# A change to a kernel

A Trainium2 kernel in raw Bass. Each change is traced through the code before it is run; then its result is given, and at the end why.

## The inputs

From the reference program:

~~~python
kernel_name = 'mk_decoder_postln_d1_seqx_r4_9b294b'
~~~

The reference program's inputs, by name, type and shape:

~~~text
x: float32 [4, 512, 256]
ctx_1024: float32 [4, 512, 256]
mask_Bx1x1xS2_ff0: float32 [4, 1, 1, 512]
L0_attn_Wq: float32 [256, 256]
L0_attn_bq: float32 [256]
L0_attn_Wk: float32 [256, 256]
L0_attn_bk: float32 [256]
L0_attn_Wv: float32 [256, 256]
L0_attn_bv: float32 [256]
L0_attn_Wg: float32 [256, 1]
L0_attn_bg: float32 [1]
L0_xattn_Wq: float32 [256, 256]
L0_xattn_bq: float32 [256]
L0_xattn_Wk: float32 [256, 256]
L0_xattn_bk: float32 [256]
L0_xattn_Wv: float32 [256, 256]
L0_xattn_bv: float32 [256]
L0_xattn_Wo: float32 [256, 256]
L0_xattn_bo: float32 [256]
L0_ffn_clip_x: float32 [1]
L0_ffn_clip_down: float32 [1]
L0_ffn_w_gate: float32 [704, 256]
L0_ffn_w_up: float32 [704, 256]
L0_ffn_w_down: float32 [256, 704]
~~~

## The kernel

This version passes the check below. Parts that the changes do not touch are left out, as marked.

~~~python
import math
from contextlib import ExitStack
import numpy as np
import concourse.bass as bass
from concourse import mybir
F32 = mybir.dt.float32
BF16 = mybir.dt.bfloat16
F16 = mybir.dt.float16
I32 = mybir.dt.int32
I8 = mybir.dt.int8
ALU = mybir.AluOpType
ACT = mybir.ActivationFunctionType
AX = mybir.AxisListType
P = 128
B, S, H = 4, 512, 256
NH, DH = 16, 16
I = 704
HC = H // P
CH = NH // HC
NT = S // P
GH = 4
NG = NH // GH
TG = GH * NT
VC = 32
IT = -(-I // P)
ISZ = [min(P, I - P * i) for i in range(IT)]
PARTS = 3
SPLIT_Q = (0, 1, 2, 0, 1, 0)
SPLIT_K = (2, 1, 0, 1, 0, 0)
SK = len(SPLIT_Q) * DH
SM = SK + PARTS * GH
SILUS = 4
RING = 4
MUL_KT = (0, 2)
DVE_LAG, ACT_LAG, POOL_LAG = 2, 0, 1
DVE_LATE = {"norm": 3, "v": 3, "wo": 3, "lpB": 3}
ACT_LATE = {"middle": 3}
POOL_LATE = {"low": 5, "shift": 0}
NP = 8
QMAX = 127.0
MAGIC = 12582912.0
LN_SHIFT = 43
HEADROOM = 8.0
EPS = 1e-5
NORMS = 2 * B + 1
LOW = -3.0e38
SCALE = 1.0 / math.sqrt(DH)
FT = B * S // P
TC = B * S // 512
STACK_DMAS = 2 * PARTS
def place(what, part):
    return PARTS - 1 - part if what == "k" else part
class Step:
    def __init__(self, p1, shift, p2, fetch, stacks):
        self.p1, self.shift, self.p2, self.fetch, self.stacks = p1, shift, p2, fetch, stacks
        self.items = [[] for _ in range(TG)]
    def exp_at(self, i):
        n = self.p2 if i < TG // 2 else self.shift
        return None if n is None else (n, (i + TG // 2) % TG)
def expand(task):
    what, rest = task[0], task[1:]
    if what in ("q", "k"):
        jobs = [task] if len(rest) == 3 else [(what, *rest, c) for c in range(HC)]
        return jobs
    if what == "v":
        return [(what, *rest, i) for i in range(NT // 2)]
    if what == "gate":
        return [("gate", *rest, 0), ("gates", *rest), ("diagonals", *rest), ("gate", *rest, 1), ("reach", *rest)]
    if what == "pens":
        return [("pen", rest[0], t, k) for t in rest[1] for k in range(PEN_OPS)]
    if what == "lpB":
        return [("lpB", *rest, kt) for kt in range(NT)]
    if what == "residual":
        return [("x1sum", *rest, t) for t in range(NT)] + [("x1stats", *rest, t) for t in range(NT)]
    if what == "ln1":
        return [("x1", *rest, t) for t in range(NT)] + [("x1T", *rest, c) for c in range(HC)]
    if what == "wo":
        return [("c2T", *rest, c) for c in range(HC)] \
            + [("wo", *rest, i) for i in range(NT // 2)] \
            + [("x2stats", *rest, t) for t in range(NT)]
    if what == "ln2" and rest[0] == B - 1:
        return [job for half in range(2) for job in
                [("x2", *rest, t) for t in range(2 * half, 2 * half + 2)] + [("last_x2max", half)]]
    if what == "ln2":
        return [("x2", *rest, t) for t in range(NT)] + [("x2max", *rest)]
    if what == "wprep":
        jobs = [("wscale", *rest)]
        if rest[0] < 2:
            return jobs + [("wround", *rest, it) for it in range(IT)] + [("wturn", *rest, c) for c in range(HC)]
        return jobs + [("wround", *rest, c) for c in range(HC)] + [("wturn", *rest, i) for i in range(3)]
    return [task]
QK_APART = 4
QUIET_SLOTS = (0, 1, 4, 5, 8, 9, 12, 13)
LONG_SLOTS = (1, 5, 9, 13)
def long_job(job):
    return job[0] in ("q", "k", "v", "wo") or job[0] == "gate" and job[2] == 0
def make_plan():
# ... lines 98 to 101 left out
    steps = []
    def add(group=None, tasks=(), at=(), fetch=(), stacks=None):
        p1 = None if group is None else groups.index(group)
        last = steps[-1] if steps else None
        if stacks is None:
            stacks = [p1 + 1] if p1 is not None and p1 + 1 < len(groups) else []
        s = Step(p1, last and last.p1, last and last.shift, list(fetch), list(stacks))
        if s.shift is not None:
            at = [(0, ("shift", s.shift)), (3, ("m", s.shift))] + list(at)
        if s.p2 is not None:
            at = [(10, ("last_context", s.p2)), (10, ("oT", s.p2)), (15, ("norm", s.p2))] + list(at)
        for slot, job in at:
            s.items[slot].append(job)
        for lo, hi, task in tasks:
            jobs, after = expand(task), lo
            for k, job in enumerate(jobs):
                slot = max(after, min(hi, lo + k * (hi - lo + 1) // len(jobs)))
                if job[0] in BANK_JOBS:
                    near = [i for i in (LONG_SLOTS if long_job(job) else QUIET_SLOTS)
                            if slot <= i <= slot + 1 and not any(j[0] in BANK_JOBS for j in s.items[i])]
                    slot = near[0] if near else slot
                    after = min(slot + (QK_APART if job[0] in ("q", "k") else 1), TG - 1)
                s.items[slot].append(job)
                if job[0] in ("q", "k"):
                    s.items[slot] += [("middle", *job), ("low", *job)]
        for slot in range(1, TG):
            if any(job[0] in BANK_JOBS for job in s.items[slot - 1]):
                continue
            s.items[slot - 1] += [("half", *job) for job in s.items[slot] if long_job(job)]
        steps.append(s)
    gate_prep, up_prep = expand(("wprep", 0)), expand(("wprep", 1))
    add(("s", 0, 0), stacks=[2, 3], fetch=[("xT", 1)],
        at=[(12, ("lpB", 0, 0)), (12, ("ln", 0)), (15, ("lpB", 0, 2))],
        tasks=[(1, 4, ("v", "s", 0)), (0, 9, ("pens", 0, (2, 3)))])
    add(("s", 0, 1), stacks=[], fetch=[("keys", 0), ("cT", 0)], at=[(2, ("lpB", 0, 1)), (5, ("lpB", 0, 3))],
        tasks=[(6, 9, ("gate", 1)), (5, 15, ("q", "s", 1)), (10, 15, ("pens", 1, (0,)))])
    add(("s", 0, 2), stacks=[], fetch=[("queries", 0), ("xres", 0)], tasks=[(1, 11, ("k", "s", 1)), (0, 15, ("pens", 1, (1,)))])
    add(("s", 0, 3), fetch=[("mask", 0), ("xres", 1)], tasks=[(0, 13, ("pens", 1, (2,)))])
    add(("s", 1, 0), at=[(15, ("ln", 1))], fetch=[("masks", 1), ("xT", 2)],
        tasks=[(1, 11, ("k", "c", 0)), (8, 14, ("v", "c", 0)), (0, 11, ("pens", 1, (3,)))])
    add(("s", 1, 1), at=[(1, ("lpB", 1, 0)), (4, ("lpB", 1, 1)), (5, ("v", "s", 1, 0)), (9, ("lpB", 1, 2)), (12, ("lpB", 1, 3))])
    add(("s", 1, 2), at=[(1, ("v", "s", 1, 1))], tasks=[(1, 5, ("residual", 0)), (8, 12, ("ln1", 0)), (3, 13, ("gate", 2))])
    add(("s", 1, 3), at=[(15, ("mask_col",))], tasks=[(1, 6, ("q", "c", 0)), (7, 8, ("mask", 0)), (2, 13, ("pens", 2, (0,)))])
    last_tile = expand(("pens", 2, (3,)))
    add(("c", 0, 0), fetch=[("cT", 1)], tasks=[(0, 15, ("pens", 2, (1,)))])
    add(("c", 0, 1), tasks=[(2, 13, ("q", "s", 2)), (0, 15, ("pens", 2, (2,)))])
    add(("c", 0, 2), at=[(3 * k, job) for k, job in enumerate(last_tile[:3])],
        tasks=[(0, 10, ("k", "s", 2)), (8, 15, ("residual", 1))])
# ... lines 150 to 169 left out
    add(("c", B - 1, 0), at=[(2 + 3 * k, job) for k, job in enumerate(up_prep[0:4])], fetch=[("weights", 2)])
    add(("c", B - 1, 1), at=[(5, ("v", "c", B - 1, 0))] + [(2 + 3 * k, job) for k, job in enumerate(up_prep[4:])])
    add(("c", B - 1, 2), at=[(1, ("v", "c", B - 1, 1))], tasks=[(4, 13, ("wo", B - 2))])
    add(("c", B - 1, 3), tasks=[(4, 12, ("ln2", B - 2))])
    add(at=[(5, ("c2T", B - 1, 0)), (9, ("first_half", B - 1))], tasks=[(2, 15, ("wprep", 2))])
    add(at=[(2, ("sigmoids",)), (15, ("first_half_of", B - 1, 2))])
    add(at=[(0, ("c2T", B - 1, 1)), (0, ("first_half_of", B - 1, 3)), (1, ("second_half", B - 1))]
        + [(2, (what, B - 1, t)) for t in range(NT) for what in ("last_x1", "x2stats")],
        tasks=[(4, 4, ("ln2", B - 1))])
    return groups, steps
PEN_OPS = 7
PROLOGUE = [("gate", 0, 0), ("gates", 0), ("diagonals", 0)] \
    + [("q", "s", 0, 0), ("middle", "q", "s", 0, 0), ("low", "q", "s", 0, 0),
       ("gate", 0, 1), ("reach", 0),
       ("k", "s", 0, 0), ("middle", "k", "s", 0, 0), ("low", "k", "s", 0, 0),
       ("q", "s", 0, 1), ("middle", "q", "s", 0, 1), ("low", "q", "s", 0, 1),
       ("k", "s", 0, 1), ("middle", "k", "s", 0, 1), ("low", "k", "s", 0, 1)] \
    + [("own_rows", r) for r in range(1, RING)] + expand(("pens", 0, range(NT // 2)))
BANK_JOBS = ("q", "k", "v", "gate", "lpB", "x1T", "c2T", "wo", "wturn", "m", "norm")
def every_job(steps):
    return PROLOGUE + [job for s in steps for slot in s.items for job in slot]
def decoder_layer(nc, a, out):
    groups, steps = make_plan()
    every = every_job(steps)
    every_set = set(every)
    unit = {job: n for n, job in enumerate(j for j in every if j[0] in BANK_JOBS)}
    qk_at = {job: n for n, job in enumerate(j for j in every if j[0] in ("q", "k"))}
    def last_self(b):
        return groups.index(("s", b, NG - 1))
    def last_cross(b):
        return groups.index(("c", b, NG - 1))
    with ExitStack() as whole:
        def sem(name):
            return whole.enter_context(nc.semaphore(name))
        ps = whole.enter_context(nc.psum_tensor("ps", [P, 8, 512], F32))
        MAX_BANKS, EXP_BANKS, PV_BANK, SIDE_BANKS = (0, 1, 2), (3, 4), 5, (6, 7)
        AHEAD = len(MAX_BANKS)
        DRAIN_T, DRAIN_BANKS, WO_BANKS = TG * (len(groups) - 2) + TG // 2, (3, 4, 0), (1, 2, 0, 3)
        def exp_bank(T):
            return EXP_BANKS[T % len(EXP_BANKS)] if T < DRAIN_T else DRAIN_BANKS[(T - DRAIN_T) % len(DRAIN_BANKS)]
        def left_bank(T):
            if T < DRAIN_T + len(EXP_BANKS):
                return T + 1 - len(EXP_BANKS)
            return T + 1 - len(DRAIN_BANKS) if T >= DRAIN_T + len(DRAIN_BANKS) else 0
        parts_d = {(x, w): nc.dram_tensor(f"parts_{x}{w}", (B, HC, PARTS, DH, CH, S), BF16, kind="Internal").ap()
                   for x in "qk" for w in "sc"}
        def sb(name, shape, dt, ctx=whole):
            return ctx.enter_context(nc.sbuf_tensor(name, shape, dt))
# ... lines 218 to 220 left out
        ones_f = sb("ones_f", [P, P], F32)
# ... lines 222 to 239 left out
        att = ExitStack()
        W = {n: sb("w_" + n, [P, HC, H], F32, att) for n in ("qs", "ks", "vs", "qc", "kc", "vc", "o")}
# ... lines 242 to 246 left out
        dist = sb("dist", [P, 2 * S - P], I32, att)
        neg_abs = sb("neg_abs", [P, 2 * S - P], F32, att)
        mask_row0 = sb("mask_row0", [P, S], F32, att)
        mask_col = sb("mask_col", [P, B, NT], F32, att)
        QS = sb("QS", [P, RING, GH, S], BF16, att)
        KS = sb("KS", [P, RING, GH, S], BF16, att)
        xT = sb("xT", [P, 2, HC, S], F32, att)
        cT = sb("cT", [P, HC, S], F32, att)
        proj = sb("proj", [P, 2, S], F32, att)
        rest = sb("rest", [P, S], F32, att)
        parts = sb("parts", [P, 2, PARTS, S], BF16, att)
        z_row = sb("z_row", [P, S], F32, att)
        z_col = sb("z_col", [P, NT], F32, att)
        w_col = sb("w_col", [P, NT], F32, att)
        reach = sb("reach", [P, NT], F32, att)
        pen = sb("pen", [P, NT, S], F32, att)
        pen_a = sb("pen_a", [P, S], F32, att)
        pen_b = sb("pen_b", [P, S], F32, att)
        lp = sb("lp", [P, NT, S], F32, att)
# ... lines 266 to 268 left out
        V = {w: sb("v_" + w, [P, NT, NH, VC], F32, att) for w in "sc"}
# ... lines 270 to 273 left out
        own_rows = sb("own_rows", [VC, GH], BF16, att)
# ... lines 275 to 304 left out
        consts = sem("consts_made")
# ... lines 306 to 308 left out
        parts_made = [sem("parts_made0"), sem("parts_made1")]
# ... lines 310 to 313 left out
        rest_made = sem("rest_made")
        middle_made = sem("middle_parts_made")
# ... lines 316 to 368 left out
        def bank(u):
            return ps[:, SIDE_BANKS[u % 2], :]
        def bank_bf(u):
            return bank(u).bitcast(BF16)
        def before(eng, u):
            if u >= 2:
                eng.wait_ge(side_free[u % 2], u // 2)
        def full(eng, u):
            eng.wait_ge(side_full[u % 2], u // 2 + 1)
        def used(eng, *units):
            for bank_no in (0, 1):
                mine = [u // 2 + 1 for u in units if u % 2 == bank_no]
                if mine:
                    eng.wait_ge(side_free[bank_no], max(mine))
        def strip(t):
            return neg_abs[:, (NT - 1 - t) * P:(NT - 1 - t) * P + S]
        def norms_of(kind, b):
            return [unit[("norm", groups.index((kind, b, g)))] for g in range(NG)]
        log_kt = [kt for kt in range(NT) if kt not in MUL_KT]
        def by_kt(x):
            return x[:, :, :].rearrange("p t (k n) -> p t k n", k=NT)[:, :, log_kt[0]::2, :]
        def logs(b, kt):
            return len(log_kt) * b + log_kt.index(kt) + 1
        def multiplied(n, kt):
            before_n = sum(k == "s" for k, _, _ in groups[:n])
            return GH * (len(MUL_KT) * before_n + MUL_KT.index(kt) + 1)
        slots = [(s, i) for s in steps for i in range(TG)]
        def slots_behind(lag, late):
            lags = sorted({lag, *late.values()}, reverse=True)
            for k in range(len(slots) + lags[0]):
                s, i = slots[k] if k < len(slots) else (None, None)
                jobs = []
                for behind in lags:
                    if 0 <= k - behind < len(slots):
                        then, at = slots[k - behind]
                        jobs += [job for job in then.items[at] if late.get(job[0], lag) == behind]
                yield s, i, jobs
        def units_of(t):
            return [unit[job] for job in expand(t) if job in unit]
        def mask_row(b):
            return mask_rest[:, b - 1, :] if b else mask_row0[:, :]
        def by_pool(n):
            return n % 5 in (1, 3) and n < IT * TC - 2
        def pools(n):
            return sum(by_pool(i) for i in range(n))
        def hidden(eng, n):
            if by_pool(n):
                eng.wait_ge(h_pool_made, pools(n + 1))
            else:
                eng.wait_ge(h_made, n + 1 - pools(n + 1))
        block = whole.enter_context(nc.Block())
        @block.sync
        def _(sp):
            def rows(w):
                return w.rearrange("(c p) n -> p c n", p=P)
            for what, pairs in (("gate", [(xT[:, 0, :, :], rows(a["xT"][0])), (wg[:, :], a["Wg"]), (bg[:, :], a["bg"])]),
# ... lines 425 to 429 left out
            def store_parts(jobs):
                for job in jobs:
                    if job[0] == "low":
                        what, kind, b, c = job[1:]
                        w = qk_at[job[1:]]
                        sp.wait_ge(parts_made[w % 2], w // 2 + 1)
                        sp.dma_start(parts_d[(what, kind)][b, c].rearrange("a d h n -> (d h) a n"),
                                     parts[:, w % 2, :, :]).then_inc(parts_stored[w % 2], 16)
            def stored(x, n):
                kind, b, g = groups[n]
                w = qk_at[(x, kind, b, g // 2)]
                sp.wait_ge(parts_stored[w % 2], 16 * (w // 2 + 1))
            def load_keys(n):
                kind, b, g = groups[n]
                slot, h = n % RING, GH * (g % 2)
                stored("k", n)
                if n >= RING:
                    sp.wait_ge(exp_scores, TG * (n - RING + 1))
                k_rows = parts_d[("k", kind)][b, g // 2, :, :, h:h + GH, :].rearrange("a d h n -> (a d) h n")
                for lo, hi in ((0, 3), (3, 5), (5, 6)):
                    sp.dma_start(KS[lo * DH:hi * DH, slot, :, :], k_rows[(PARTS - hi + lo) * DH:PARTS * DH, :, :])\
                        .then_inc(stack_loaded[slot], 16)
            def load_queries(n):
                kind, b, g = groups[n]
                slot, h = n % RING, GH * (g % 2)
                stored("q", n)
                q_rows = parts_d[("q", kind)][b, g // 2, :, :, h:h + GH, :].rearrange("a d h n -> (a d) h n")
                for lo, hi in ((0, 3), (3, 5), (5, 6)):
                    sp.dma_start(QS[lo * DH:hi * DH, slot, :, :], q_rows[0:(hi - lo) * DH, :, :])\
                        .then_inc(stack_loaded[slot], 16)
            def load_stack(n):
                load_keys(n)
                load_queries(n)
            first = [job for job in PROLOGUE if job[-1] == 0]
            store_parts(first)
            load_stack(0)
            store_parts([job for job in PROLOGUE if job not in first])
            load_stack(1)
            def load_shift(n):
                used(sp, unit[("m", n)])
                sp.dma_start(QS[SK:SM, n % RING, :, :], mT[:, :].unsqueeze(1).broadcast_to((PARTS * GH, GH, S)))\
                    .then_inc(shift_loaded, 16)
            def load_weight(n):
                src = a[("w_gate", "w_up", "w_down")[n]]
                if n == 2:
                    for c in range(HC):
                        sp.dma_start(w_raws[2][:, c * I:(c + 1) * I], src[c * P:(c + 1) * P, :])\
                            .then_inc(w_loaded[n], 16)
                else:
                    sp.dma_start(w_raw[n][:, 0:IT - 1, :], rows(src[0:P * (IT - 1), :])).then_inc(w_loaded[n], 16)
                    sp.dma_start(w_raw[n][0:ISZ[-1], IT - 1, :], src[P * (IT - 1):I, :]).then_inc(w_loaded[n], 16)
            def fetch(what, b):
                if what == "xT":
                    if b >= 2:
                        used(sp, *units_of(("v", "s", b - 2)))
                    sp.dma_start(xT[:, b % 2, :, :], rows(a["xT"][b])).then_inc(loaded["xT"], 16)
                elif what == "cT":
                    if b:
                        used(sp, *units_of(("v", "c", b - 1)))
                    sp.dma_start(cT[:, :, :], rows(a["cT"][b])).then_inc(loaded["cT"], 16)
                elif what == "xres":
                    if b >= 2:
# ... lines 492 to 550 left out
        def _(pool):
            g = nc.gpsimd
            made = 0
            def const(ins):
                nonlocal made
                made += 1
                ins.then_inc(consts, 1)
                pool.wait_ge(consts, made)
            const(g.memset(ones_f[:, :], 1.0))
            const(g.memset(minus_half[:, :], -0.5))
# ... lines 561 to 575 left out
            def inverse_deviation(first=0, last=NT - 1):
                nonlocal norms
                norms += 1
                pool.wait_ge(var_made, norms)
                k, tiles = norms % 2, slice(first, last + 1)
                link(g.tensor_scalar(rstd[:, k, tiles], mv[:, k, tiles, 1], EPS, None, ALU.add))
                g.tensor_tensor(rstd[:, k, tiles], rstd[:, k, tiles], minus_half[:, tiles], ALU.pow).then_inc(rstd_made, 1)
            def link(ins):
                nonlocal chain
                chain += 1
                ins.then_inc(pool_step, 1)
                pool.wait_ge(pool_step, chain)
            def multiply(n, i):
                T = TG * n + i
                kt = i // GH
                if groups[n][2] == 0 and i % GH == 0:
                    used(pool, unit[("lpB", groups[n][1], kt)])
                pool.wait_ge(exp_done, T + 1)
                g.tensor_tensor(probs[:, T % NP, :], probs[:, T % NP, :], penT[:, MUL_KT.index(kt), :], ALU.mult)\
                    .then_inc(pen_applied, 1)
            def shift(n):
                pool.wait_ge(max_done, TG * (n + 1))
                if n:
                    full(pool, unit[("m", n - 1)])
                m = mx[:, n % 2, :, :]
                link(g.tensor_scalar(mrest[:, :, :], m, -1.0, HEADROOM if groups[n][0] == "s" else 0.0, ALU.mult, ALU.add))
                link(g.tensor_copy(mparts[:, :, 0, :], mrest[:, :, :]))
                link(g.tensor_tensor(mrest[:, :, :], mrest[:, :, :], mparts[:, :, 0, :], ALU.subtract))
                link(g.tensor_copy(mparts[:, :, 1, :], mrest[:, :, :]))
                g.tensor_tensor(mparts[:, :, 2, :], mrest[:, :, :], mparts[:, :, 1, :], ALU.subtract)\
                    .then_inc(shift_made, 1)
            def do(job):
                if job[0] == "shift":
                    shift(job[1])
                elif job[0] in ("q", "k"):
                    w = qk_at[job]
                    used(pool, unit[job])
                    if w:
                        pool.wait_ge(parts_made[(w - 1) % 2], (w - 1) // 2 + 1)
                    g.tensor_tensor(rest[:, :], proj[:, w % 2, :], parts[:, w % 2, place(job[0], 0), :], ALU.subtract)\
                        .then_inc(rest_made, 1)
                elif job[0] == "low":
                    w = qk_at[job[1:]]
                    pool.wait_ge(middle_made, w + 1)
                    g.tensor_tensor(parts[:, w % 2, place(job[1], 2), :], rest[:, :],
                                    parts[:, w % 2, place(job[1], 1), :], ALU.subtract)\
                        .then_inc(parts_made[w % 2], 1)
                elif job[0] == "x2stats" and job[1] == B - 1:
                    if job[2] % 2:
                        inverse_deviation(job[2] - 1, job[2])
                elif job[0] in ("x1stats", "x2stats") and job[2] == NT - 1:
                    inverse_deviation()
                elif job[0] == "x1bias":
                    used(pool, *[unit[("x1T", job[1], c)] for c in range(HC)])
                    pool.wait_ge(loaded["queries"], 16 * 3)
                    rows = x1[:, job[1] % 2, :, :]
                    g.tensor_tensor(rows, rows, bias_o[:, :].unsqueeze(1).broadcast_to((P, NT, H)), ALU.add)\
                        .then_inc(x1_biased, 1)
            for job in PROLOGUE:
                do(job)
            for s, i, items in slots_behind(POOL_LAG, POOL_LATE):
                e = s and s.exp_at(i)
                if e and groups[e[0]][0] == "s" and e[1] // GH in MUL_KT:
                    multiply(*e)
                for job in items:
                    do(job)
            for n in range(IT * TC):
                if by_pool(n):
                    it, tc, m, k = n // TC, n % TC, ISZ[n // TC], pools(n)
# ... lines 645 to 660 left out
        def _(act):
            s_ = nc.scalar
            def copy_out(dst, src, u):
                return s_.activation(dst, src, ACT.Copy).then_inc(side_free[u % 2], 1)
            def do(job):
                what, u = job[0], unit.get(job)
                if u is not None and what not in ("v", "wo", "norm") and job != ("wturn", 2, 2):
                    full(act, u)
                if what in ("q", "k"):
# ... lines 670 to 673 left out
                    if w >= 2:
                        act.wait_ge(parts_made[w % 2], w // 2)
                        act.wait_ge(parts_stored[w % 2], 16 * (w // 2))
                    for dst in (proj[:, w % 2, :], parts[:, w % 2, place(what, 0), :]):
                        ins = s_.activation(dst, bank(u), ACT.Identity, bias=bias_qk[:, col, c:c + 1],
                                            scale=SCALE if what == "q" else 1.0)
                    ins.then_inc(side_free[u % 2], 1)
                elif what == "middle":
                    w = qk_at[job[1:]]
                    act.wait_ge(rest_made, w + 1)
                    s_.activation(parts[:, w % 2, place(job[1], 1), :], rest[:, :], ACT.Copy).then_inc(middle_made, 1)
                elif what == "gate":
                    b, i = job[1:]
                    if b:
                        act.wait_ge(pen_made, b)
                    if i == 0:
                        s_.activation(z_col[:, :], bank(u)[:, 0:NT], ACT.Exp, bias=bg[:, :], scale=-1.0)\
                            .then_inc(side_free[u % 2], 1)
                    else:
                        copy_out(z_row[:, :], bank(u), u)
                elif what == "reach":
                    if job[1]:
                        act.wait_ge(pen_made, job[1])
                    act.wait_ge(gates_made, job[1] + 1)
                    s_.activation(reach[:, :], w_col[:, :], ACT.Exp, scale=math.log(S - 2.0)).then_inc(reach_exp, 1)
                elif what == "own_rows":
                    s_.activation(KS[SK:SK + VC, job[1], :, :], own_rows[:, :].unsqueeze(2).broadcast_to((VC, GH, S)),
                                  ACT.Copy).then_inc(own_rows_made, 1)
                elif what == "ln":
                    b = job[1]
                    act.wait_ge(pen_made, b + 1)
                    if b:
                        used(act, *units_of(("lpB", b - 1))[2:])
                    s_.activation(by_kt(lp), by_kt(pen), ACT.Ln, scale=2.0 ** LN_SHIFT).then_inc(lp_made, 1)
                elif what == "lpB":
                    b, kt = job[1:]
# ... lines 710 to 717 left out
                    else:
                        s_.activation(lpT_hi[:, log_kt.index(kt), :], bank(u), ACT.Copy).then_inc(lp_hi_made, 1)
                elif what == "x1T":
                    copy_out(x1T[:, job[2], :], bank(u), u)
# ... lines 722 to 728 left out
                elif what == "oT":
                    n = job[1]
                    act.wait_ge(pv_done, NT * (n + 1))
                    if n:
                        full(act, unit[("norm", n - 1)])
                    s_.activation(oT[:, :], ps[:, PV_BANK, :], ACT.Copy).then_inc(o_copied, 1)
                elif what == "sigmoids":
                    act.wait_ge(loaded["masks"], 16 * 2)
                    s_.activation(sig[:, :], clips[:, :], ACT.Exp, scale=-1.0).then_inc(f_exp, 1)
                elif what == "wturn":
                    n, i = job[1:]
# ... lines 740 to 746 left out
            def exponential(n, i):
                kind, b, g = groups[n]
                T = TG * n + i
                act.wait_ge(exp_scores, T + 1)
                if i % GH == 0 and T >= NP:
                    act.wait_ge(pv_done, (T - NP) // GH + 1)
                if kind == "c" and i == 0:
                    act.wait_ge(mask_col_made, 1)
                bias = mask_col[:, b, i // GH:i // GH + 1] if kind == "c" else 0.0
                s_.activation(probs[:, T % NP, :], ps[:, exp_bank(T), :], ACT.Exp, bias=bias)\
                    .then_inc(exp_done, 1)
            s_.preload_act_table_set("natural_log_exp_and_others")
            act.wait_ge(consts, 5 + PARTS)
            do(("own_rows", 0))
            act.wait_ge(gate_ready, 1)
# ... lines 762 to 769 left out
            act.wait_ge(f_exp, 1)
            s_.activation(table_call[:, :], clips[:, :], ACT.Silu).then_inc(table_ready, 1)
            def take_x(c):
                act.wait_ge(xq_turned, c + 1)
                s_.activation(xqT[:, :, c * 512:(c + 1) * 512],
                              ps[:, 4 + c, :].bitcast(BF16).rearrange("p (c n) -> p c n", c=HC), ACT.Copy)\
                    .then_inc(xqT_made, 1)
# ... lines 777 to 793 left out
            def rounded(tc, which):
                for lo, hi in which:
                    m, cols = ISZ[lo], slice(tc * 512, (tc + 1) * 512)
                    s_.activation(h_clip[0:m, lo:hi, cols], h_all[0:m, lo:hi, cols], ACT.Copy, scale=scal[0:m, 8:9])\
                        .then_inc(h_rounded, 1)
            def integers(tc, which, made):
                for i, (lo, hi) in enumerate(which):
                    m, cols = ISZ[lo], slice(tc * 512, (tc + 1) * 512)
                    act.wait_ge(h_rounded, made + i + 1)
                    s_.activation(h_int[0:m, lo:hi, cols], h_clip[0:m, lo:hi, cols], ACT.Copy).then_inc(h_ints, 1)
            act.wait_ge(h_scale_made, 1)
            rounded(0, H_GROUPS[1:])
# ... lines 806 to 818 left out
        def _(dve):
# ... lines 820 to 822 left out
            def leave(ins):
                nonlocal chain
                chain += 1
                ins.then_inc(dve_step, 1)
            def settle():
                nonlocal settled
                if settled < chain:
                    dve.wait_ge(dve_step, chain)
                    settled = chain
            def link(ins):
                leave(ins)
                settle()
            def row_max(n, i):
                kind, b, g = groups[n]
                j, t = i // NT, i % NT
                dve.wait_ge(max_scores, TG * n + i + 1)
                if kind == "s":
                    v.tensor_reduce(mx[:, n % 2, t, j:j + 1], ps[:, MAX_BANKS[(TG * n + i) % AHEAD], :], AX.X, ALU.max)\
                        .then_inc(max_done, 1)
                    return
                v.tensor_tensor_reduce(out=unused[:, (TG * n + i) % AHEAD, :], in0=ps[:, MAX_BANKS[(TG * n + i) % AHEAD], :],
                                       in1=mask_row(b),
                                       scale=1.0, scalar=LOW, op0=ALU.add, op1=ALU.max,
                                       accum_out=mx[:, n % 2, t, j:j + 1]).then_inc(max_done, 1)
            def normalise(n):
                kind, b, g = groups[n]
                u = unit[("norm", n)]
                full(dve, u)
                if n:
                    used(dve, unit[("norm", n - 1)])
                o = bank(u).rearrange("p (t j d) -> p t j d", t=NT, j=GH)
                link(v.reciprocal(rsum[:, :, :], o[:, :, :, DH]))
                v.tensor_tensor(
                    ctxt[kind][:, :, GH * DH * g:GH * DH * (g + 1)].rearrange("p t (j d) -> p t j d", j=GH),
                    o[:, :, :, 0:DH], rsum[:, :, :].unsqueeze(3).broadcast_to((P, NT, GH, DH)), ALU.mult)\
                    .then_inc(side_free[u % 2], 1)
            def statistics(src, t, first=0, last=NT - 1):
                ins = v.bn_stats(stats[:, t, :], src[:, t, :])
                if t == last:
                    link(ins)
                    k = (norms[0] + 1) % 2
                    norms[0] += 1
                    for i in range(first, last + 1):
                        ins = v.bn_aggr(mv[:, k, i, :], stats[:, i, :])
                    ins.then_inc(var_made, 1)
            def normal(dst, src, t, done):
                if t == 0:
                    dve.wait_ge(rstd_made, norms[0])
                k = norms[0] % 2
                ins = v.tensor_scalar(dst, src, mv[:, k, t, 0:1], rstd[:, k, t:t + 1], ALU.subtract, ALU.mult)
                if t == NT - 1:
                    ins.then_inc(done, 1)
            def round_to(dst, src, inverse):
                link(v.tensor_scalar(dst, src, inverse, -QMAX - 1.0, ALU.mult, ALU.max))
                return v.tensor_scalar(dst, dst, QMAX, MAGIC, ALU.min, ALU.add)
# ... lines 878 to 923 left out
            def round_weight(n, i):
# ... lines 925 to 938 left out
                if i == (IT if n < 2 else HC) - 1:
                    ins.then_inc(w_quantised, 1)
            def do(job):
                what, u = job[0], unit.get(job)
                if what in ("pen", "x1stats", "gates", "diagonals"):
# ... lines 944 to 950 left out
                elif what == "diagonals":
                    if job[1] == 0:
                        dve.wait_ge(consts, 7 + PARTS)
                    for t in range(NT):
                        ins = v.tensor_scalar(pen_a[:, t * P:(t + 1) * P], ident_f[:, :], z_col[:, t:t + 1], None,
                                              ALU.mult)
                    ins.then_inc(diagonals_made, 1)
                elif what == "reach":
                    dve.wait_ge(reach_exp, job[1] + 1)
                    v.tensor_scalar(reach[:, :], reach[:, :], 2.0, None, ALU.add).then_inc(reach_made, 1)
                elif what == "mask_col":
                    dve.wait_ge(loaded["masks"], 16 * 2)
# ... lines 963 to 968 left out
                elif what == "v":
                    w, b, i = job[1:]
                    full(dve, u)
                    if b == 0:
                        dve.wait_ge(consts, N_CONSTS)
                        dve.wait_ge(loaded["v" if w == "s" else "keys"], 16 * (2 if w == "s" else 3))
                    if b:
# ... lines 976 to 1003 left out
                elif what == "mask":
                    dve.wait_ge(loaded[f"mask{job[1]}"], 16)
                    rows = mask_rest[:, :, :] if job[1] else mask_row0[:, :]
                    v.tensor_scalar(rows, rows, -1000000000.0, None, ALU.mult).then_inc(mask_made, 1)
                    dve.wait_ge(mask_made, job[1] + 1)
                elif what == "wo":
# ... lines 1010 to 1039 left out
                elif what == "last_x2max":
# ... lines 1041 to 1043 left out
                    v.tensor_reduce(amax[:, B - 1 + half:B + half], x2[:, tiles, :], AX.XY, ALU.max,
                                    apply_absolute_value=True).then_inc(x2_max, 1)
                elif what == "x2":
                    b, t = job[1:]
                    normal(x2[:, NT * b + t, :], x1[:, b % 2, t, :], t, x2_made)
                elif what == "x2max":
                    b = job[1]
                    dve.wait_ge(x2_made, b + 1)
                    v.tensor_reduce(amax[:, b:b + 1], x2[:, NT * b:NT * b + NT, :], AX.XY, ALU.max,
                                    apply_absolute_value=True).then_inc(x2_max, 1)
                elif what == "wscale":
                    weight_scales(job[1])
                elif what == "wround":
                    round_weight(*job[1:])
                elif job == ("wturn", 2, 2):
                    full(dve, u)
                    v.tensor_copy(down_row[:, :], bank(u)[:, 0:H]).then_inc(side_free[u % 2], 1)
            dve.wait_ge(consts, 4)
            link(v.tensor_copy(neg_abs[:, :], dist[:, :]))
            link(v.scalar_tensor_tensor(neg_abs[:, :], neg_abs[:, :], -1.0, neg_abs[:, :], ALU.mult, ALU.min))
            dve.wait_ge(loaded["gate"], 16 * 3)
            v.tensor_scalar(bg[:, :], bg[:, :], -1.0, None, ALU.mult).then_inc(gate_ready, 1)
            dve.wait_ge(loaded["qk"], 16 * 3)
            v.tensor_scalar(bias_qk[:, 0:3:2, :], bias_qk[:, 0:3:2, :], SCALE, None, ALU.mult).then_inc(biases, 1)
            for job in PROLOGUE:
                do(job)
            v.memset(amax[:, :], 0.0)
            v.memset(w_scale[:, :], 1.0)
            for s, i, items in slots_behind(DVE_LAG, DVE_LATE):
                if s is not None and s.p1 is not None:
                    row_max(s.p1, i)
                for job in items:
                    do(job)
            def whole_max(cols, which, dst):
                v.tensor_reduce(scal[:, 0:1], amax[:, cols], AX.X, ALU.max).then_inc(f_top, 1)
                dve.wait_ge(f_bank, 2 * which + 1)
                link(v.tensor_reduce(scal[0:1, 2:3], ps[0:1, 6, 0:P], AX.X, ALU.max))
                v.tensor_scalar(scal[0:1, 3:4], scal[0:1, 2:3], sig[0:1, which:which + 1], 1.0 / QMAX,
                                ALU.mult, ALU.mult).then_inc(f_top, 1)
                dve.wait_ge(f_bank, 2 * which + 2)
                leave(v.tensor_copy(scal[:, dst:dst + 1], ps[:, 7, 0:1]))
                link(v.reciprocal(scal[:, dst + 1:dst + 2], ps[:, 7, 0:1]))
# ... lines 1086 to 1088 left out
            def quantise_x(c):
                rows = slice(c * NT, (c + 1) * NT)
                link(v.tensor_scalar(x_clip[:, rows, :], x2[:, rows, :], scal[:, 6:7], None, ALU.mult))
                v.tensor_copy(xq[:, rows, :], x_clip[:, rows, :]).then_inc(xq_made, 1)
            quantise_x(0)
            v.tensor_scalar(f_scale[:, :], w_scale[:, 0:2 * IT], scal[:, 5:6], None, ALU.mult).then_inc(scales_made, 1)
# ... lines 1095 to 1097 left out
            def hidden_max(k):
                it, tc, m = 2 * k // TC, 2 * k % TC, ISZ[2 * k // TC]
                hidden(dve, 2 * k)
                hidden(dve, 2 * k + 1)
                v.tensor_reduce(amax[0:m, IT + k:IT + k + 1], h_all[0:m, it, tc * 512:(tc + 2) * 512], AX.X, ALU.max,
                                apply_absolute_value=True).then_inc(h_maxima, 1)
            for n in range(IT * TC):
                it, tc, m = n // TC, n % TC, ISZ[n // TC]
# ... lines 1106 to 1116 left out
            def integers(tc, which):
                cols = slice(tc * 512, (tc + 1) * 512)
                for lo, hi in which:
                    m = ISZ[lo]
                    leave(v.tensor_scalar(h_clip[0:m, lo:hi, cols], h_all[0:m, lo:hi, cols], scal[0:m, 8:9], None, ALU.mult))
                settle()
                for lo, hi in which:
                    m = ISZ[lo]
                    v.tensor_copy(h_int[0:m, lo:hi, cols], h_clip[0:m, lo:hi, cols]).then_inc(h_ints_by_vector, 1)
            def scale_rows(tc):
                dve.wait_ge(down_full, tc + 1)
                o = ps[:, 0:NT, 0:H] if tc == 0 \
                    else ps[:, DOWN_BANKS[tc]:DOWN_BANKS[tc] + 2, :].rearrange("p a (b n) -> p (a b) n", b=2)
                return v.tensor_tensor(y[:, tc, :, :], o, out_row[:, :].unsqueeze(1).broadcast_to((P, NT, H)), ALU.mult)
            def row_statistics(tc):
                link(v.tensor_tensor(y[:, tc, :, :], y[:, tc, :, :], x2[:, NT * tc:NT * tc + NT, :], ALU.add))
                if tc:
                    dve.wait_ge(var_made, NORMS + tc)
                if tc >= 2:
                    dve.wait_ge(y_made, tc - 1)
                for t in range(NT):
                    statistics(y[:, tc, :, :], t)
# ... lines 1139 to 1165 left out
        def _(pe):
            mm, tr = nc.tensor.matmul, nc.tensor.transpose
            def do(job):
                half = job[0] == "half"
                if half:
# ... lines 1171 to 1175 left out
                if what in ("q", "k"):
# ... lines 1177 to 1186 left out
                    else:
                        pe.wait_ge(loaded["xT"], 16 * b)
                    for k in halves:
                        ins = mm(bank(u), W[what + kind][:, k, c * P:(c + 1) * P], src[:, k, :],
# ... lines 1191 to 1198 left out
                elif what == "gate":
                    b, i = job[1:]
                    if b and i == 0:
                        pe.wait_ge(loaded["xT"], 16 * b)
                    if i == 0:
                        for t in [t for h in halves for t in range(h * NT // 2, (h + 1) * NT // 2)]:
# ... lines 1205 to 1276 left out
            def turn(u, tiles):
                for i, x in enumerate(tiles):
                    ins = tr(bank(u)[:, i * P:(i + 1) * P], x, ident_f[:, :])
                ins.then_inc(side_full[u % 2], 1)
            def products(u, i, src, w, halves):
                for tt in halves:
                    for k in range(HC):
                        ins = mm(bank(u)[:, tt * H:(tt + 1) * H], src[:, k, (2 * i + tt) * P:(2 * i + tt + 1) * P],
                                 w[:, k, :], start=k == 0, stop=k == HC - 1)
                if 1 in halves:
                    ins.then_inc(side_full[u % 2], 1)
            def max_tile(n, i):
                j, t, slot = i // NT, i % NT, n % RING
                if i == 0:
                    pe.wait_ge(stack_loaded[slot], 16 * STACK_DMAS * (n // RING + 1))
                if TG * n + i >= AHEAD:
                    pe.wait_ge(max_done, TG * n + i + 1 - AHEAD)
                mm(ps[:, MAX_BANKS[(TG * n + i) % AHEAD], :], QS[0:SK, slot, j, t * P:(t + 1) * P], KS[0:SK, slot, j, :],
                   start=True, stop=True).then_inc(max_scores, 1)
            def exp_tile(n, i):
                kind, b, g = groups[n]
                kt, j, slot, T = i // GH, i % GH, n % RING, TG * n + i
                if i == 0:
                    pe.wait_ge(shift_loaded, 16 * (n + 1))
                    if n < RING:
                        pe.wait_ge(own_rows_made, n + 1)
                logged = kind == "s" and kt not in MUL_KT
                if logged and g == 0 and j == 0:
                    used(pe, unit[("lpB", b, kt)])
                if left_bank(T) > 0:
                    pe.wait_ge(exp_done, left_bank(T))
                elif T >= DRAIN_T:
                    pe.wait_ge(max_done, TG * len(groups))
                o = ps[:, exp_bank(T), :]
                ins = mm(o, KS[0:SM, slot, j, kt * P:(kt + 1) * P], QS[0:SM, slot, j, :],
                         start=True, stop=not logged)
                if logged:
                    k = log_kt.index(kt)
                    mm(o, ident_h[:, :], lpT_hi[:, k, :], start=False, stop=False)
                    ins = mm(o, ident_h[:, :], lpT_lo[:, k, :], start=False, stop=True)
                ins.then_inc(exp_scores, 1)
            def context(n, kt):
                kind, b, g = groups[n]
                if kt == 0:
                    if n:
                        pe.wait_ge(o_copied, n)
                used(pe, unit[("v", kind, b, kt // 2)])
                T = TG * n + GH * kt
                if kind == "s" and kt in MUL_KT:
                    pe.wait_ge(pen_applied, multiplied(n, kt))
                else:
                    pe.wait_ge(exp_done, T + GH)
                for j in range(GH):
                    ins = mm(ps[VC * j:VC * (j + 1), PV_BANK, :], V[kind][:, kt, GH * g + j, :],
                             probs[:, (T + j) % NP, :], start=kt == 0, stop=kt == NT - 1)
                ins.then_inc(pv_done, 1)
            pe.wait_ge(loaded["gate"], 16 * 3)
            for job in PROLOGUE:
                do(job)
            pe.wait_ge(loaded["v"], 16 * 2)
            pe.wait_ge(consts, N_CONSTS)
            for i in range(AHEAD):
                max_tile(0, i)
            for s in steps:
                for i in range(TG):
                    if s.p1 is not None and TG * s.p1 + i + AHEAD < TG * len(groups):
                        max_tile(s.p1 + (i + AHEAD) // TG, (i + AHEAD) % TG)
                    e = s.exp_at(i)
                    if e:
                        exp_tile(*e)
                        if e[1] % GH == 2 and e[1] > GH:
                            context(e[0], e[1] // GH - 1)
                    for job in s.items[i]:
                        do(job)
            def move_max(which):
                pe.wait_ge(f_top, 2 * which + 1)
                tr(ps[0:1, 6, 0:P], scal[:, 0:1], ident_f[:, :]).then_inc(f_bank, 1)
                pe.wait_ge(f_top, 2 * which + 2)
                mm(ps[:, 7, 0:1], ones_f[0:1, :], scal[0:1, 3:4], start=True, stop=True).then_inc(f_bank, 1)
            move_max(0)
            def turn_x(n):
                pe.wait_ge(xq_made, n + 1)
                for c in range(HC):
                    for t in range(NT):
                        o = (c * NT + t) * P
                        ins = tr(ps[:, 4 + n, :].bitcast(BF16)[:, o:o + P], xq[:, n * NT + t, c * P:(c + 1) * P],
                                 ident_b[:, :])
                ins.then_inc(xq_turned, 1)
# ... lines 1365 to 1410 left out
DOWN_BANKS = (0, 4, 6, 0)
H_GROUPS = ((0, 3), (3, IT - 1), (IT - 1, IT))
N_CONSTS = 12 + PARTS
def kernel(**inputs):
# ... lines 1415 to 1420 left out
    def by_dim(w):
        return w.reshape(*w.shape[:-1], HC, CH, DH).swapaxes(-1, -2).reshape(w.shape)
    def on_rows(w):
        return np.broadcast_to(w, (P, w.shape[-1]))
    def by_partition(w):
        return w.reshape(-1, P).T
# ... lines 1427 to 1442 left out
    for name, v in arrays.items():
        v = np.ascontiguousarray(v)
        sent[f"in_{name}"] = v
        args[name] = nc.dram_tensor(f"in_{name}", v.shape, mybir.dt.from_np(v.dtype), kind="ExternalInput").ap()
    out = nc.dram_tensor("out", (B * S, H), F32, kind="ExternalOutput").ap()
# ... lines 1448 to 1451 left out
~~~

## The check

Each version is built for the chip and then run in the instruction-level simulator with its race detector on. The run must end, and the outputs must be finite and agree with the reference within bounds. A version can fail by a data race, a semaphore race, a deadlock, NaN or inf, wrong values, a read of memory that it has not written, or a refusal by the build. The simulator fills memory that was never written with NaN and refuses most reads of bytes that still belong to an earlier tile. The race detector takes semaphore waits and drains, with what follows from them, as order. Queue order serves between TensorE's matmuls and transposes, except in the row-tile case below; on another engine it does not order a compute instruction's write after an earlier compute instruction's read, whatever the distance. It also counts as data races, when nothing orders them, two engines on one PSUM bank and 32-partition quadrant, reads included; two matmuls from different row tiles of one tiling mode into one bank and quadrant; and two Pool instructions in which different Q7 cores both read or both write the same 16 partitions, the cores being counted from each operand's start partition. A wait on an engine's compute instruction covers its earlier compute instructions. Most reads of SBUF or PSUM bytes last written under another tensor's name are refused, padding included.

## Change 1, to the kernel above

~~~diff
--- before.py
+++ after.py
@@ -131,8 +131,9 @@
         steps.append(s)
     gate_prep, up_prep = expand(("wprep", 0)), expand(("wprep", 1))
     add(("s", 0, 0), stacks=[2, 3], fetch=[("xT", 1)],
-        at=[(12, ("lpB", 0, 0)), (12, ("ln", 0)), (15, ("lpB", 0, 2))],
-        tasks=[(1, 4, ("v", "s", 0)), (0, 9, ("pens", 0, (2, 3)))])
+        at=[(k // 2, job) for k, job in enumerate(expand(("pens", 0, range(NT)))[FIRST_PENS:])]
+        + [(12, ("lpB", 0, 0)), (12, ("ln", 0)), (15, ("lpB", 0, 2))],
+        tasks=[(1, 4, ("v", "s", 0))])
     add(("s", 0, 1), stacks=[], fetch=[("keys", 0), ("cT", 0)], at=[(2, ("lpB", 0, 1)), (5, ("lpB", 0, 3))],
         tasks=[(6, 9, ("gate", 1)), (5, 15, ("q", "s", 1)), (10, 15, ("pens", 1, (0,)))])
     add(("s", 0, 2), stacks=[], fetch=[("queries", 0), ("xres", 0)], tasks=[(1, 11, ("k", "s", 1)), (0, 15, ("pens", 1, (1,)))])
@@ -178,13 +179,17 @@
         tasks=[(4, 4, ("ln2", B - 1))])
     return groups, steps
 PEN_OPS = 7
-PROLOGUE = [("gate", 0, 0), ("gates", 0), ("diagonals", 0)] \
-    + [("q", "s", 0, 0), ("middle", "q", "s", 0, 0), ("low", "q", "s", 0, 0),
-       ("gate", 0, 1), ("reach", 0),
-       ("k", "s", 0, 0), ("middle", "k", "s", 0, 0), ("low", "k", "s", 0, 0),
-       ("q", "s", 0, 1), ("middle", "q", "s", 0, 1), ("low", "q", "s", 0, 1),
-       ("k", "s", 0, 1), ("middle", "k", "s", 0, 1), ("low", "k", "s", 0, 1)] \
-    + [("own_rows", r) for r in range(1, RING)] + expand(("pens", 0, range(NT // 2)))
+FIRST_PENS = 8
+def prologue():
+    def part(what, c):
+        return (what, "s", 0, c), ("middle", what, "s", 0, c), ("low", what, "s", 0, c)
+    pens = expand(("pens", 0, range(NT)))[:FIRST_PENS]
+    (q0, q0_middle, q0_low), (k0, k0_middle, k0_low) = part("q", 0), part("k", 0)
+    (q1, q1_middle, q1_low), (k1, k1_middle, k1_low) = part("q", 1), part("k", 1)
+    return [("gate", 0, 0), ("gates", 0), ("diagonals", 0), q0, ("reach", 0), k0, q0_middle, q0_low, ("gate", 0, 1),
+            k0_middle, pens[0], k0_low, *pens[1:4], q1, q1_middle, *pens[4:5], q1_low, k1, k1_middle, *pens[5:6],
+            k1_low] + [("own_rows", r) for r in range(1, RING)] + pens[6:]
+PROLOGUE = prologue()
 BANK_JOBS = ("q", "k", "v", "gate", "lpB", "x1T", "c2T", "wo", "wturn", "m", "norm")
 def every_job(steps):
     return PROLOGUE + [job for s in steps for slot in s.items for job in slot]
@@ -462,7 +467,8 @@
                 load_queries(n)
             first = [job for job in PROLOGUE if job[-1] == 0]
             store_parts(first)
-            load_stack(0)
+            load_queries(0)
+            load_keys(0)
             store_parts([job for job in PROLOGUE if job not in first])
             load_stack(1)
             def load_shift(n):
@@ -631,8 +637,6 @@
                     rows = x1[:, job[1] % 2, :, :]
                     g.tensor_tensor(rows, rows, bias_o[:, :].unsqueeze(1).broadcast_to((P, NT, H)), ALU.add)\
                         .then_inc(x1_biased, 1)
-            for job in PROLOGUE:
-                do(job)
             for s, i, items in slots_behind(POOL_LAG, POOL_LATE):
                 e = s and s.exp_at(i)
                 if e and groups[e[0]][0] == "s" and e[1] // GH in MUL_KT:
@@ -1065,8 +1069,25 @@
             v.tensor_scalar(bg[:, :], bg[:, :], -1.0, None, ALU.mult).then_inc(gate_ready, 1)
             dve.wait_ge(loaded["qk"], 16 * 3)
             v.tensor_scalar(bias_qk[:, 0:3:2, :], bias_qk[:, 0:3:2, :], SCALE, None, ALU.mult).then_inc(biases, 1)
+            def first_rest(job):
+                w = qk_at[job]
+                used(dve, unit[job])
+                if w:
+                    dve.wait_ge(parts_made[(w - 1) % 2], (w - 1) // 2 + 1)
+                v.tensor_tensor(rest[:, :], proj[:, w % 2, :], parts[:, w % 2, place(job[0], 0), :], ALU.subtract)\
+                    .then_inc(rest_made, 1)
+            def first_low(job):
+                w = qk_at[job[1:]]
+                dve.wait_ge(middle_made, w + 1)
+                v.tensor_tensor(parts[:, w % 2, place(job[1], 2), :], rest[:, :], parts[:, w % 2, place(job[1], 1), :],
+                                ALU.subtract).then_inc(parts_made[w % 2], 1)
             for job in PROLOGUE:
-                do(job)
+                if job[0] in ("q", "k"):
+                    first_rest(job)
+                elif job[0] == "low":
+                    first_low(job)
+                else:
+                    do(job)
             v.memset(amax[:, :], 0.0)
             v.memset(w_scale[:, :], 1.0)
             for s, i, items in slots_behind(DVE_LAG, DVE_LATE):
@@ -1330,11 +1351,17 @@
                     ins = mm(ps[VC * j:VC * (j + 1), PV_BANK, :], V[kind][:, kt, GH * g + j, :],
                              probs[:, (T + j) % NP, :], start=kt == 0, stop=kt == NT - 1)
                 ins.then_inc(pv_done, 1)
+            def keep_clock(count, weights, rows):
+                for _ in range(count):
+                    mm(ps[:, EXP_BANKS[0], 0:rows.shape[-1]], weights, rows, start=True, stop=True)
+            pe.wait_ge(consts, 1)
+            keep_clock(8, ones_f[:, :], ones_f[:, :])
             pe.wait_ge(loaded["gate"], 16 * 3)
             for job in PROLOGUE:
                 do(job)
             pe.wait_ge(loaded["v"], 16 * 2)
             pe.wait_ge(consts, N_CONSTS)
+            keep_clock(5, ones_f[:, :], xT[:, 0, 0, :])
             for i in range(AHEAD):
                 max_tile(0, i)
             for s in steps:
@@ -1346,6 +1373,8 @@
                         exp_tile(*e)
                         if e[1] % GH == 2 and e[1] > GH:
                             context(e[0], e[1] // GH - 1)
+                    if s.p1 == 0:
+                        keep_clock(2, KS[0:SK, 0, 0, 0:P], KS[0:SK, 0, 1, :])
                     for job in s.items[i]:
                         do(job)
             def move_max(which):
~~~

### Trace

**1. The diff, hunk by hunk.**
- Step ("s",0,0): the list `expand(("pens", 0, range(NT)))[FIRST_PENS:]` (28 - 8 = 20 jobs) goes to slots `k // 2`, 0 to 9, replacing pens of tiles 2 and 3.
- `PROLOGUE`: a new order of the same q, k, gate, middle, low and own_rows jobs, with 8 pens rather than 14. `unit` and `qk_at` are derived from it.
- Sync: `load_queries(0)` now comes before `load_keys(0)`.
- Pool: its `for job in PROLOGUE: do(job)` is removed.
- Vector: `first_rest` and `first_low` take over that work on `rest`, `proj` and `parts`, with `rest_made`, `middle_made` and `parts_made`.
- Tensor: `keep_clock` writes PSUM bank `EXP_BANKS[0]` = 3, reading `ones_f`, `xT` slot 0 or `KS` slot 0. It runs before the prologue, after it, and in each slot where `s.p1 == 0`.

**2. The new order, written out.** The list returned by `prologue()` is: gate(0,0); gates; diagonals; q0; reach; k0; q0_middle; q0_low; gate(0,1); k0_middle; pen 0; k0_low; pens 1-3; q1; q1_middle; pen 4; q1_low; k1; k1_middle; pen 5; k1_low; own_rows 1-3; pens 6-7.
Bank units become gate(0,0)=0, q0=1, k0=2, gate(0,1)=3, q1=4, k1=5. `qk_at` counts only q and k jobs: q0=0, k0=1, q1=2, k1=3. Every engine takes its numbers from the same dictionaries, so bank parity agrees: q0 is in bank 7, k0 in bank 6.

**3. Tensor and Scalar engines over the first trips.** Are the side banks handed on under the new numbers? Unit 2 (k0) follows unit 0 in bank 6, and unit 3 follows unit 1 in bank 7; `before` asks for `side_free[u % 2] >= u // 2`, that is 1 in each case.
On Scalar, gate(0,0) writes `z_col` and frees bank 6. q0 writes `proj[:, 0]` and `parts[:, 0, 0]` and raises `side_free[1]` to 1. `reach` waits for `gates_made`, which Vector makes from `z_col`. k0 writes `proj[:, 1]` and `parts[:, 1, 2]`, since `place("k", 0)` is 2, and raises `side_free[0]` to 2. Its `if w >= 2` waits do not apply at w = 1.
Scalar next reaches q0_middle, `act.wait_ge(rest_made, w + 1)`, that is 1. So far nothing blocks on these two engines.

**4. Vector over the same jobs.** The branches are `if job[0] in ("q", "k"): first_rest(job)`, `elif job[0] == "low": first_low(job)`, else `do(job)`.
- q0: w = 0. `used(dve, unit[job])` asks for `side_free[1] >= 1`, met by Scalar. `if w:` is false. `rest` is written and `rest_made` becomes 1.
- reach: waits `reach_exp >= 1`, met by Scalar's `reach`, which depends only on `gates_made`. Vector's own `gates` lies earlier in its queue.
- k0: w = 1. `used` asks for `side_free[0] >= 2`, met. Then `dve.wait_ge(parts_made[(w - 1) % 2], (w - 1) // 2 + 1)` is `parts_made[0] >= 1`.

Who raises `parts_made[0]` to 1? In the printed code it is raised by a low job: `.then_inc(parts_made[w % 2], 1)` in `first_low`, or in Pool's `"low"` branch. The job with w = 0 is q0_low, and in the prologue only Vector now executes it. In the list of step 2, q0_low stands two places after k0.

Vector issues in program order, so at k0 it waits for an increment attached to an instruction that it would issue only after that wait.

**5. Can another engine supply the increment?** Pool's low branch serves the main-loop jobs. The earliest such jobs are q and k of batch 1, numbered w = 4 onward. An even one would increment `parts_made[0]`.
Could Pool run ahead and release Vector by accident? Before any low, Pool handles q with w = 4: it waits `used(pool, unit[job])` and then `pool.wait_ge(parts_made[1], 2)`. Index 1 needs the lows of k0 and k1, both behind the blocked wait on Vector. Pool's low with w = 4 further waits `middle_made >= 5`. Neither is reachable.
Pool is also stopped by `shift(0)`, waiting `max_done >= 16`, which Vector's `row_max` would produce. Nothing releases the wait.

**6. Spread of the stall.** Scalar can finish q0_middle, raising `middle_made` to 1. It can also copy gate(0,1) to `z_row`, as `if b:` is false for batch 0. Then k0_middle wants `rest_made >= 2`, which the blocked k0 would give.
Sync waits in `store_parts(first)` on `parts_made[0] >= 1`, so no stack load starts.
Tensor can run its prologue matmuls until `before` stops it: k1, unit 5, needs `side_free[1] >= 2`, supplied by gate(0,1). q1, unit 4, needs `side_free[0] >= 2`, already met. It can thus clear the prologue, but `max_tile(0, 0)` waits `stack_loaded[0] >= 96`, which never arrives.
Every engine ends at a wait rooted in Vector's k0.

**7. Was the wait harmless in the earlier version?** There the order was q0, middle q0, low q0, then k0, so the engine that waited had already issued q0's low. The wait protects the single `rest` buffer: k0 may not overwrite `rest` until q0's low has read it. The move of k0 ahead of q0_low is what contradicts the wait; the change of engine keeps the same condition. For q1 (w = 2) it is `parts_made[1] >= 1`, with k0_low earlier in the list. For k1 (w = 3) it is `parts_made[0] >= 2`, with q1_low earlier. Only k0 is out of place.

**8. The remaining places: does any fail before the hang?**
- First `keep_clock`: `pe.wait_ge(consts, 1)`. `ones_f` is the first `const`, and Pool waits after each one, so value 1 means it is written. Stationary and moving operands are fp32 in SBUF, 128 columns, within one bank.
- Bank 3 during this stretch: side jobs use 6 and 7, row maxima 0 to 2, context 5. The exponentials' first tile comes in step 1 at slot 8 (`exp_at` uses `shift`, None in step 0). Tensor is alone there, and its matmul writes land in issue order, as the Trainium skill's PSUM page states.
- Second `keep_clock`: `xT[:, 0, 0, :]` was covered by `loaded["gate"] >= 48`; 512 fp32 columns fill one bank.
- Third: only step 0 has `p1 == 0`; `KS` slot 0 rows 0 to 95 were awaited by `max_tile(0, 0)`. This is past the stall.
- Query-before-key loading shares `stack_loaded[0]`, awaited only at the total of 6 × 16.
- The pens' bodies are left out and are not guessed at; the first pen comes after the blocked k0 on Vector.

**9. Forecast.** The certain fault is Vector's k0 waiting for `parts_made[0] >= 1` while q0_low, its only reachable source, stands behind it in Vector's queue. This holds on every schedule, very early in the run. No race or unwritten read was found in the work that precedes it. The version is expected to deadlock.

Verdict before the run: it deadlocks (chance of passing: 3 in 100).

### Result

The version deadlocked.

~~~text
DeadlockException: Deadlock detected!
simulate(): machine quiescent with 48 timeline(s) still parked — deadlock:
  core 0 I-1446: parked on SemWait { wait: SyncWait { sync_type: semaphore, id: 131, ant_name: Some("rest_made"), wait_mode: sem_ge_imm, wait_value: Some(2), wait_reg: None }, receive_overhead_ns: 8 }
  core 0 I-3320: parked on SemWait { wait: SyncWait { sync_type: semaphore, id: 121, ant_name: Some("parts_made0"), wait_mode: sem_ge_imm, wait_value: Some(1), wait_reg: None }, receive_overhead_ns: 7 }
  core 0 I-5406: parked on SemWait { wait: SyncWait { sync_type: semaphore, id: 127, ant_name: Some("stack_loaded0"), wait_mode: sem_ge_imm, wait_value: Some(96), wait_reg: None }, receive_overhead_ns: 29 }
[cut]
~~~

## Trying a fix

Step 4 found it. `parts_made0` at 1 is the wait of Vector's k0, and equally of Sync's first store; `rest_made` at 2 is Scalar's k0_middle; `stack_loaded0` at 96 is `max_tile(0, 0)`. The message is cut there. Placing q0_low before k0 supplies the missing increment.

~~~diff
--- before.py
+++ after.py
@@ -187,5 +187,5 @@
     (q0, q0_middle, q0_low), (k0, k0_middle, k0_low) = part("q", 0), part("k", 0)
     (q1, q1_middle, q1_low), (k1, k1_middle, k1_low) = part("q", 1), part("k", 1)
-    return [("gate", 0, 0), ("gates", 0), ("diagonals", 0), q0, ("reach", 0), k0, q0_middle, q0_low, ("gate", 0, 1),
+    return [("gate", 0, 0), ("gates", 0), ("diagonals", 0), q0, ("reach", 0), q0_middle, q0_low, k0, ("gate", 0, 1),
             k0_middle, pens[0], k0_low, *pens[1:4], q1, q1_middle, *pens[4:5], q1_low, k1, k1_middle, *pens[5:6],
             k1_low] + [("own_rows", r) for r in range(1, RING)] + pens[6:]
~~~

Scalar's q0_middle needs only q0's `rest`; q0_low then raises `parts_made[0]` to 1 before Vector reaches k0. Units and `qk_at` stay as they were, and q1 and k1 already follow the lows they need. The wait still protects `rest`. The risk is a fault that the hang hid, in the left-out pen bodies with their new split or in `keep_clock`; the printed orderings there appear sound. Chance of passing: 85 in 100.

The patched version passed the check.

The run confirms that the q0_low-first order ends the deadlock and that the left-out pen bodies raise no failure; the patched version was not run on a chip. This is a cure: the wait that guards `rest` stays and can now be met. It gives up Scalar's copy of k0 ahead of q0_middle. Moving only Vector's `first_rest` for k0 behind q0_low might keep that; it is untested.

## Why change 1 failed

An engine's queue takes its instructions in order, so it cannot pass a wait that only its own later instruction satisfies. In the passing kernel the same wait stood on Pool, protected by the order q0, middle, low, k0.

A chip would hang too (not run): the Trainium skill's page on debugging hangs lists unsatisfiable semaphore waits as a cause.

The trace in hindsight. The forecast of a deadlock was right. Step 4 decided it by finding the increment later in the waiting queue, step 5 closed the other supplier, and step 6 predicted the stalled waits on Scalar and Tensor.

Step 8 named the pens' bodies as left out and rested nothing on them. It found no fault in `keep_clock` and the query-first load, and of these the deadlocked run reached only the first two `keep_clock` calls; the patched version keeps both and passed the simulator, which settles nothing about a chip.

To carry over. When jobs are reordered in a list that several engines walk, recompute each wait's index and value, and check that the increment it needs does not stand later in the waiting engine's own queue, nor behind another engine's wait that in turn needs that queue to go on. If a wait guards a single buffer, keep each overwrite after the last read of the old contents; overlapping two rounds of use needs a second copy as well as a changed wait.
